# A change to a kernel

A Trainium2 kernel in raw Bass. Each change is traced through the code before it is run; then its result is given, and at the end why.

## The inputs

From the reference program:

~~~python
kernel_name = 'mk_decoder_preln_d1_seqx_r2_47ac77'
~~~

The reference program's inputs, by name, type and shape:

~~~text
x: float32 [16, 224, 512]
ctx_1024: float32 [16, 750, 512]
mask_1x1xSxS2_fk1: float32 [1, 1, 224, 750]
L0_attn_norm_w: float32 [512]
L0_attn_W_in: float32 [512, 2048]
L0_attn_conv_w: float32 [1024, 4]
L0_attn_conv_b: float32 [1024]
L0_attn_W_x: float32 [1024, 96]
L0_attn_W_dt: float32 [64, 1024]
L0_attn_b_dt: float32 [1024]
L0_attn_A_log: float32 [1024, 16]
L0_attn_D: float32 [1024]
L0_attn_W_out: float32 [1024, 512]
L0_xattn_Wq: float32 [512, 512]
L0_xattn_bq: float32 [512]
L0_xattn_Wk: float32 [512, 512]
L0_xattn_bk: float32 [512]
L0_xattn_Wv: float32 [512, 512]
L0_xattn_bv: float32 [512]
L0_xattn_Wo: float32 [512, 512]
L0_xattn_bo: float32 [512]
L0_ffn_w1: float32 [2048, 512]
L0_ffn_b1: float32 [2048]
L0_ffn_w2: float32 [512, 2048]
L0_ffn_b2: float32 [512]
~~~

## The kernel

This version passes the check below. Parts that the changes do not touch are left out, as marked.

~~~python
from contextlib import ExitStack
import numpy as np
import concourse.bass as bass
from concourse import mybir
P = 128
F32 = mybir.dt.float32
F32R = mybir.dt.float32r
ALU = mybir.AluOpType
ACT = mybir.ActivationFunctionType
AX_X = mybir.AxisListType.X
BANK = 512
EPS = 1e-5
# ... lines 13 to 54 left out
class Early:
    def __init__(self, mem, L, D, DI, R, N, KEYS, F, KC=125):
        TT, KD, M, FT = L // 2, D // P, DI // P, F // P
# ... lines 58 to 76 left out
        for name, shape, at, dtype in (
            ("x_0", [P, 4, D], place["keys0"], F32), ("x_1", [P, 4, D], place["hT"], F32),
            ("x_2", [P, 4, D], place["hT"] + 4 * row, F32), ("rows", [P, 4, D], place["v0"], F32),
            ("rowsT_hi", [P, KD, 4 * P], place["wq"], F32R), ("rowsT_lo", [P, KD, 4 * P], place["xt0"], F32R),
            *((f"{name}_w2_{i}", [P, D], at, dtype) for name, dtype in (("raw", F32), ("sign", F32R))
              for i, at in enumerate((place["keys0"] + 4 * row, place["v0"] + 4 * row, place["v0"] + 5 * row))),
# ... lines 83 to 95 left out
def mamba_phase(nc, t, x1_dram, bc_dram, du_dram, k_dram, v_dram, wsum, ident, shared, early):
    B, L, D = t["x"].shape
# ... lines 98 to 100 left out
    M = DI // P
# ... lines 102 to 110 left out
    PAIRS = M // 2
    SLOTS = G4 * M
# ... lines 113 to 119 left out
    KC = 125
    CHUNKS = t["ctxT"].shape[2] // KC
# ... lines 122 to 124 left out
    UNITS = 2 * CHUNKS
    OUTS = len(shared.kv_out)
    LAST = M - 2
# ... lines 128 to 131 left out
    with ExitStack() as stack:
# ... lines 133 to 167 left out
        S = mem.semaphores(
# ... lines 169 to 173 left out
            "tap", "conv", "z", "xs", "zs", "xd_ps", "xd", "bc", "dt_ps", "log_part", "square", "part",
# ... lines 175 to 185 left out
        def spaced(first, step):
            return [first + step * pair for pair in range(PAIRS)]
        FIRST = {
            "row_stats": [-65], "squares": [-60], "guess": [-58], "gains": [-54], "h": [-53], "hT": [-51], "keep_hT": [-50],
# ... lines 190 to 194 left out
        SECOND = {
            "load": [-20], "row_stats": [-16], "squares": [-15], "guess": [-14], "gains": [-13], "h": [-12], "hT": [-11],
            "keep_hT": [-10], "load_x": [-7, 1, 3, 5], "load_z": [-6, 2, 4, 6], "x": spaced(0, 2), "tap": spaced(1, 2),
# ... lines 198 to 201 left out
        LATER = {
            "load": [-68], "row_stats": [-64], "squares": [-60], "guess": [-58], "gains": [-54], "h": [-53], "hT": [-51],
            "keep_hT": [-50], "load_x": spaced(-52, 4), "load_z": spaced(-50, 4), "x": spaced(-49, 4), "tap": spaced(-48, 4),
# ... lines 205 to 220 left out
        for n, slot in enumerate(kv_slot):
# ... lines 222 to 225 left out
        bank_of = {}
        def products(g):
            return (G4 - 1) * (g // G4) + g % G4
        def in_unit(b, name, pair):
            if b == 0:
                return pair + (PAIRS if name == "z" else 0)
            return 2 * (PAIRS * b + pair) + (name == "z")
        of_unit = {in_unit(b, name, pair): (name, PAIRS * b + pair)
                   for b in range(B) for name in ("x", "z") for pair in range(PAIRS)}
        def rows(buffer):
            return buffer[:, 0:CHUNK].rearrange("p (q l) -> p q l", q=Q)
        def pair_of_tiles(name, b, pair):
            return work[:, bank_of[name, b, pair], 0:2 * L].rearrange("p (j l) -> p j l", j=2)
        def tensor_program():
            freed = [None] * BANKS
            turn = [0]
            def take_bank(unit, sem, value):
                bank = bank_of[unit] = turn[0] % BANKS
                turn[0] += 1
                if freed[bank] is not None:
                    pe.wait_ge(*freed[bank])
                freed[bank] = (S[sem], value)
                return bank
# ... lines 249 to 258 left out
            def transpose_h(b):
                pe.wait_ge(S["h"], 2 * (b + 1))
                for half in range(2):
                    bank = take_bank(("hT", b, half), "hT", 2 * b + half + 1)
                    for k in range(2 * half, 2 * half + 2):
                        for i in range(2):
                            col = (k % 2) * L + i * TT
                            mm = pe.transpose(work[:, bank, col:col + TT], h[:, i, k * P:(k + 1) * P],
                                              ident[0:TT, 0:TT])
                    mm.then_inc(S["hT_ps"], 1)
            def project(b, name, pair):
# ... lines 270 to 272 left out
                bank = take_bank((name, b, pair), "z" if name == "z" else "conv", PAIRS * b + pair + 1)
# ... lines 274 to 279 left out
            def x_dbl(b):
                bank = take_bank(("xd", b, 0), "bc", b + 1)
# ... lines 282 to 286 left out
            def dt_raw(b, pair):
                bank = take_bank(("dt", b, pair), "part", PAIRS * b + pair + 1)
# ... lines 289 to 294 left out
            def out_proj(b, i):
                bank = take_bank(("o", b, i), "sum", 2 * b + i + 1)
                pe.wait_ge(S["gated"], b + 1)
                if b == 0:
                    pe.wait_ge(S["w_out_in"], 16)
                for m in range(M):
                    if b == B - 1 and m == LAST:
                        pe.wait_ge(S["gated"], B + 1)
                    mm = pe.matmul(work[0:TT, bank, :], yT[b % 2][:, m, i * TT:(i + 1) * TT], w_out[:, m, :],
                                   start=(m == 0), stop=(m == M - 1))
                mm.then_inc(S["o_ps"], 1)
# ... lines 306 to 313 left out
            def project_kv(n):
                chunk, side, half = n // 4, n % 2, n % 4 // 2
                bank = take_bank(("kv", n), "kv", n + 1)
# ... lines 317 to 332 left out
            for slot in slots:
# ... lines 334 to 345 left out
                for b in range(B):
                    if slot - b * SLOTS in O_SLOTS:
                        out_proj(b, O_SLOTS.index(slot - b * SLOTS))
# ... lines 349 to 352 left out
        def scalar_program():
# ... lines 354 to 384 left out
            def keep_hT(b):
                if b:
                    act.wait_ge(S["z_ps"], PAIRS * b)
                for half in range(2):
                    act.wait_ge(S["hT_ps"], 2 * b + half + 1)
                    for j in range(2):
                        k = 2 * half + j
                        e = act.activation(hT[:, k, :], work[:, bank_of["hT", b, half], j * L:(j + 1) * L],
                                           ACT.Copy, scale=norm_w[:, k:k + 1])
                    e.then_inc(S["hT"], 1)
            def keep_kv(n):
                out, bank = kv_out[n % OUTS], bank_of["kv", n]
# ... lines 397 to 407 left out
            def last_tap(b, pair):
                bank = bank_of["x", b, pair]
                act.wait_ge(S["x_ps"], PAIRS * b + pair + 1)
# ... lines 411 to 417 left out
            def keep_z(b, pair):
                bank = bank_of["z", b, pair]
                act.wait_ge(S["z_ps"], PAIRS * b + pair + 1)
# ... lines 421 to 425 left out
            def silus_x(b):
                act.wait_ge(S["conv"], PAIRS * (b + 1))
# ... lines 428 to 432 left out
            def silus_z(b):
                act.wait_ge(S["z"], PAIRS * (b + 1))
# ... lines 435 to 437 left out
            def keep_xd(b):
                bank = bank_of["xd", b, 0]
                act.wait_ge(S["xd_ps"], b + 1)
                if b:
                    act.wait_ge(S["dt_ps"], PAIRS * b)
# ... lines 443 to 445 left out
            def softplus_parts(b, pair):
                n = PAIRS * b + pair
# ... lines 448 to 458 left out
            def softplus_log(b, pair):
                n = PAIRS * b + pair
                cols = slice(2 * pair, 2 * pair + 2)
                act.wait_ge(S["part"], n + 1)
# ... lines 463 to 474 left out
            def wait_for_room():
                for name, value in (("xd_ps", B), ("dt_ps", PAIRS * B), ("hT_ps", 2 * B), ("z_ps", PAIRS * B), ("dt", B),
                                    ("u", B), ("part", PAIRS * B), ("gated", B - 1), ("du_out", 16 * B),
# ... lines 478 to 509 left out
            for slot in slots:
# ... lines 511 to 528 left out
                for b, _ in due(slot, "keep_hT"):
                    keep_hT(b)
# ... lines 531 to 552 left out
        def vector_program():
# ... lines 554 to 564 left out
            def older_taps(b, pair):
                bank = bank_of["x", b, pair]
                dve.wait_ge(S["tap"], PAIRS * b + pair + 1)
# ... lines 568 to 578 left out
            def softplus_series(b, pair):
                cols = slice(2 * pair, 2 * pair + 2)
                series = pair_of_tiles("dt", b, pair)
                dve.wait_ge(S["square"], PAIRS * b + pair + 1)
# ... lines 583 to 585 left out
                dve.scalar_tensor_tensor(
                    out=dt[:, cols, :], in0=series, scalar=LOG1P_SMALL * (LOG1P_SMALL ** 2 / 3 - LOG1P_SMALL / 2 + 1),
                    in1=dt[:, cols, :], op0=ALU.min, op1=ALU.add).then_inc(S["part"], 1)
# ... lines 589 to 603 left out
            def add_y(turn_of):
                b, pair = turn_of // PAIRS, turn_of % PAIRS
# ... lines 606 to 610 left out
            def add_residual(b, i):
                bank = bank_of["o", b, i]
                dve.wait_ge(S["o_ps"], 2 * b + i + 1)
                dve.wait_ge(S["res"], b + 1)
                dve.tensor_tensor(xt[b % XS][:, i, :], xt[b % XS][:, i, :], work[0:TT, bank, :],
                                  ALU.add).then_inc(S["sum"], 1)
# ... lines 617 to 641 left out
            for slot in slots:
# ... lines 643 to 659 left out
                for b in range(B):
                    at = slot - b * SLOTS
                    if at - 3 in O_SLOTS:
                        add_residual(b, O_SLOTS.index(at - 3))
# ... lines 664 to 666 left out
        def gpsimd_program():
# ... lines 668 to 701 left out
            def softplus_sum(b):
                pool.wait_ge(S["part"], PAIRS * (b + 1))
                pool.wait_ge(S["log_part"], PAIRS * (b + 1))
# ... lines 705 to 710 left out
            def gate(b):
                pool.wait_ge(S["y"], PAIRS * (b + 1))
                pool.wait_ge(S["zs"], 2 * (b + 1))
                pool.tensor_tensor(yT[b % 2][:], yT[b % 2][:], zs[b % ZS][:], ALU.mult).then_inc(S["gated"], 1)
            def gate_last(tiles, pairs):
                b = B - 1
                pool.wait_ge(S["y"], PAIRS * b + pairs)
# ... lines 718 to 727 left out
            for slot in range(slots[0], ALL + 50):
# ... lines 729 to 743 left out
                if slot == ALL - 1:
                    gate_last(slice(0, LAST), PAIRS - 1)
                if slot == ALL + 4:
                    gate_last(slice(LAST, M), PAIRS)
                    rsqrt_of_next()
        def sync_program():
# ... lines 750 to 797 left out
            def load_ctx(chunk):
                if chunk >= 2:
                    sp.wait_ge(S["kv_ps"], 4 * (chunk - 1))
                b, first = chunk // (CHUNKS // 2), chunk % (CHUNKS // 2) * WIDE
# ... lines 802 to 816 left out
            for slot in slots:
# ... lines 818 to 832 left out
                for n in kept_at.get(slot - 1, ()):
                    store_kv(n)
                    if n % 4 == 3 and n // 4 + 2 < CHUNKS // 2 * B:
# ... lines 836 to 857 left out
def attention_phase(nc, t, x1_dram, x2_dram, k_dram, v_dram, mv_dram, mv2, row_mv, wsum, ident, shared, early, sps):
    B, D, KEYS = t["ctxT"].shape
# ... lines 860 to 862 left out
    HEADS = 16
    DH = D // HEADS
    GROUP = P // DH
    GROUPS = HEADS // GROUP
    SLOTS = HEADS
    KC = 125
    CHUNKS = KEYS // KC
    HALF = KEYS // 2
    PAIRS = CHUNKS // 2
    SCALE = float(DH) ** -0.5
    N_ALL = B * SLOTS
    assert KC * CHUNKS == KEYS and CHUNKS % 2 == 0 and 2 * L <= BANK
    pe, act, dve, pool, sp = nc.tensor, nc.scalar, nc.vector, nc.gpsimd, nc.sync
    with ExitStack() as stack:
        mem = Memory(nc, stack, "b_")
        wq, wo, bq, mask, ln, hT = (early[name] for name in ("wq", "wo", "bq", "mask", "ln", "hT"))
        bv = mem.sbuf("bv", [P, KD])
        bv_wide = mem.sbuf("bv_wide", [P, KD, TT])
        bo = mem.sbuf("bo", [P, D])
        stats1, mv1, var_eps, guess, tmp, rstd = (early[n] for n in ("stats", "mv", "var_eps", "guess", "tmp", "rstd"))
        keys = [early["keys0"], mem.sbuf("keys1", [P, GROUPS, KEYS])]
        q32 = [mem.sbuf(f"q32_{i}", [P, L]) for i in range(2)]
        v = [early["v0"], mem.sbuf("v1", [KC, CHUNKS, D])]
        xt = [early["xt0"], mem.sbuf("xt1", [TT, 2, D])]
        stats = mem.sbuf("stats", [TT, 2, 6])
        sc = [*(mem.sbuf(f"sc{i}", [TT, GROUP, KEYS]) for i in range(2)),
              mem.inside("sc2", [TT, GROUP, KEYS], shared.scores)]
        half_min = mem.sbuf("half_min", [TT, 2, GROUP])
        nmax = mem.sbuf("nmax", [TT, 3, GROUP])
        esum = mem.sbuf("esum", [TT, 2, HEADS])
        rsum = mem.sbuf("rsum", [TT, 2, GROUP])
        rwide = mem.sbuf("rwide", [TT, 2, GROUP, DH])
        pT = [mem.sbuf(f"pT{i}", [KC, 2, GROUP * CHUNKS, TT]) for i in range(2)]
        rb = mem.sbuf("rb", [P, L])
        oT = [mem.sbuf(f"oT{i}", [P, GROUPS, L]) for i in range(2)]
        x2_var, x2_guess, x2_tmp = (mem.sbuf(name, [TT, 2]) for name in ("x2_var", "x2_guess", "x2_tmp"))
        alpha2 = mem.sbuf("alpha2", [P, KD])
        diag = mem.sbuf("diag", [P, KD, P])
        ones = mem.sbuf("ones", [P, P])
        last_w2 = mem.arena("last_w2", [P, D])
        raw_w2 = [*(early[f"raw_w2_{i}"] for i in range(3)), mem.inside("raw_w2_3", [P, D], last_w2)]
        s2 = [*(early[f"sign_w2_{i}"] for i in range(3)), mem.inside("sign_w2_3", [P, D], last_w2, F32R)]
        alpha1, alpha2_row, b1, b2 = (early[name] for name in ("alpha1", "alpha2_row", "b1", "b2"))
        rows_in, rows, rowsT = early["x_0"], early["rows"], (early["rowsT_hi"], early["rowsT_lo"])
        F = t["w1"].shape[0]
# ... lines 908 to 914 stand in the diff
        ups = mem.psum("ups", [P, 2, BANK])
        S = mem.semaphores(
            "bv_in", "bo_in", "w1_in", "k0", "k1",
            "xin0", "xin1", "xout0", "xout1", "stats1", "row_var", "row_log", "row_guess", "rstd",
            "ln", "res", "unit", "hT", "q32", "v0", "v1", "bv", "bo",
            "s_ps", "ttr", "nmax", "exp", "t_ps", "pt_act", "pt_dve",
            "rwide", "rb", "pv", "oT", "x2", "x2_read", "stats", "stats_out", "dve_step", "pool_step",
            "x2_var", "x2_log", "x2_guess", "x2_rstd", "biases", "const", "alpha2", "alpha2_row", "s1", "mv_in0", "mv_in1",
            "rows_in", "w2_in", "w2", "rows", "rows_hi", "rows_lo", "f_ps")
        slots = range(-6, B * SLOTS + SLOTS // 2 + 4)
        unit_of, bank_of = {}, {}
        def buffer_of(block):
            return block % 3 if block < THREE else (block - THREE) % 2
        def used_by(block):
            return next((n for n in range(block - 1, -1, -1) if buffer_of(n) == buffer_of(block)), None)
        def loads(b):
            return b // 2 + b % 2
        def pairs_of(tile):
            return tile // PAIRS, tile % PAIRS
        def place(m, pair):
            first = m % 2 * 2 * CHUNKS + 4 * pair
            return pT[m // GROUP % 2][:, m // 2 % 2, first:first + 4, :]
        def transposed(tile):
            return tps[0:KC, tile % 2, 0:4 * TT].rearrange("p (c l) -> p c l", c=4)
        def tensor_program():
            freed = [None, None]
            count = [0]
            def take_bank(unit, sem, value):
                bank = bank_of[unit] = count[0] % 2
                count[0] += 1
                if freed[bank] is not None:
                    pe.wait_ge(*freed[bank])
                freed[bank] = (S[sem], value)
                return bank
# ... lines 949 to 952 left out
            def transpose_h(b, part):
                bank = take_bank(("hT", b, part), "hT", 2 * (b - 1) + part + 1)
                pe.wait_ge(S["ln"], b)
                for k2 in range(2):
                    for i in range(2):
                        mm = pe.transpose(ups[:, bank, k2 * L + i * TT:k2 * L + (i + 1) * TT],
                                          ln[:, i, (2 * part + k2) * P:(2 * part + k2 + 1) * P], ident[0:TT, 0:TT])
                signal(("hT", b, part), mm)
            def value_bias():
                bank = take_bank("bv", "bo", 1)
# ... lines 963 to 967 left out
            def project_q(b, g):
                G = b * GROUPS + g
                bank = take_bank(("q", G, 0), "q32", G + 1)
                if b:
                    pe.wait_ge(S["hT"], 2 * b)
                for k in range(KD):
                    mm = pe.matmul(ups[:, bank, 0:L], wq[:, k, g * P:(g + 1) * P], hT[:, k, :],
                                   start=(k == 0), stop=(k == KD - 1))
                signal(("q", G, 0), mm)
            def scores(n):
                G, i, half = n // GROUP, n // 2 % 2, n % 2
                b, g = G // GROUPS, G % GROUPS
                if b:
                    pe.wait_ge(S[f"k{b % 2}"], 16 * loads(b))
                pe.wait_ge(S["q32"], G + 1)
                if n:
                    pe.wait_ge(S["ttr"], GROUP * n)
                for j in range(GROUP):
                    rows = slice(j * DH, (j + 1) * DH)
                    mm = pe.matmul(sps[0:TT, j, 0:HALF], q32[G % 2][rows, i * TT:(i + 1) * TT],
                                   keys[b % 2][rows, g, half * HALF:(half + 1) * HALF], start=True, stop=True)
                mm.then_inc(S["s_ps"], 1)
            def transpose_p(m, pair):
                tile = m * PAIRS + pair
                pe.wait_ge(S["exp"], 2 * m + (1 if pair == 0 else 2))
                if tile >= 2:
                    n, before = pairs_of(tile - 2)
                    if before == 1:
                        pe.wait_ge(S["pt_dve"], n + 1)
                    else:
                        pe.wait_ge(S["pt_act"], 2 * n + before // 2 + 1)
                for c in range(4):
                    head, chunk = divmod(4 * pair + c, CHUNKS)
                    mm = pe.transpose(tps[0:KC, tile % 2, c * TT:(c + 1) * TT],
                                      sc[buffer_of(m // 2)][:, 2 * (m % 2) + head, chunk * KC:(chunk + 1) * KC],
                                      ident[0:TT, 0:TT])
                mm.then_inc(S["t_ps"], 1)
            def spread_sums(G):
                bank = take_bank(("r", G, 0), "rb", G + 1)
                pe.wait_ge(S["rwide"], G + 1)
                for i in range(2):
# ... lines 1009 to 1027 stand in the diff
                for g in range(GROUPS):
                    mm = pe.matmul(ups[0:TT, bank, :], oT[b % 2][:, g, i * TT:(i + 1) * TT], wo[:, g, :],
                                   start=(g == 0), stop=(g == GROUPS - 1))
                signal(("o", b, i), mm)
            def spread_alpha():
                bank = take_bank("alpha", "alpha2_row", 1)
                pe.wait_ge(S["const"], KD + 1)
                for k in range(KD):
                    mm = pe.matmul(ups[:, bank, k * P:(k + 1) * P], ones[:], diag[:, k, :], start=True, stop=True)
                signal("alpha", mm)
            def transpose_rows(k):
                bank = take_bank(("rows", k), "rows_lo", k + 1)
                pe.wait_ge(S["rows"], 1)
                for i in range(4):
                    mm = pe.transpose(ups[:, bank, i * P:(i + 1) * P], rows[:, i, k * P:(k + 1) * P], ident[:])
                signal(("rows", k), mm)
            def hidden(f):
                pe.wait_ge(S["s1"], KD)
                pe.wait_ge(S["rows_lo"], KD)
                pe.wait_ge(S["ttr"], GROUP * N_ALL)
                for k in range(KD):
                    for part in range(2):
                        mm = pe.matmul(sps[:, f, 0:T], shared.s1[:, k, f * P:(f + 1) * P], rowsT[part][:, k, :],
                                       start=(k == 0 and part == 0), stop=(k == KD - 1 and part == 1))
                mm.then_inc(S["f_ps"], 1)
            for slot in slots:
# ... lines 1054 to 1086 stand in the diff
                hidden(f)
            pe.wait_ge(S["f_ps"], 3)
        def scalar_program():
            def keep_hT(b, part):
                act.wait_ge(S["unit"], unit_of["hT", b, part])
                act.wait_ge(S["unit"], unit_of["q", b * GROUPS - 1, 0])
                act.activation(hT[:, 2 * part:2 * part + 2, :],
                               ups[:, bank_of["hT", b, part], 0:2 * L].rearrange("p (k l) -> p k l", k=2),
                               ACT.Copy).then_inc(S["hT"], 1)
            def guess_rsqrt(b):
                act.wait_ge(S["row_var"], b)
                act.activation(guess[:], var_eps[:], ACT.Ln).then_inc(S["row_log"], 1)
                act.wait_ge(S["row_log"], b)
                act.activation(guess[:], guess[:], ACT.Exp, scale=-0.5).then_inc(S["row_guess"], 1)
            def keep_q(G):
                g = G % GROUPS
                act.wait_ge(S["unit"], unit_of["q", G, 0])
                if G >= 2:
                    act.wait_ge(S["s_ps"], GROUP * (G - 1))
                act.activation(q32[G % 2][:], ups[:, bank_of["q", G, 0], 0:L], ACT.Identity, bias=bq[:, g:g + 1],
                               scale=SCALE).then_inc(S["q32"], 1)
            def exponential(n):
                block, j = n // GROUP, n % GROUP
                G = block // 2
                head = G % GROUPS * GROUP + j
                act.wait_ge(S["nmax"], block + 1)
                if G >= GROUPS:
                    act.wait_ge(S["rwide"], G - GROUPS + 1)
                scores = sc[buffer_of(block)][:, j, :]
                act.activation(scores, scores, ACT.Exp, scale=-1.0, bias=nmax[:, block % 3, j:j + 1],
                               accum_out=esum[:, block % 2, head:head + 1]).then_inc(S["exp"], 1)
            def keep_pT(m, pair):
                tile = m * PAIRS + pair
                act.wait_ge(S["t_ps"], tile + 1)
                if m >= 2 * GROUP:
                    act.wait_ge(S["pv"], m // GROUP - 1)
                act.activation(place(m, pair), transposed(tile), ACT.Copy).then_inc(S["pt_act"], 1)
            def keep_sums(G):
                act.wait_ge(S["unit"], unit_of["r", G, 0])
                if G:
                    act.wait_ge(S["oT"], G)
                act.activation(rb[:], ups[:, bank_of["r", G, 0], 0:L], ACT.Copy).then_inc(S["rb"], 1)
            def sign_w1(k, loaded):
                act.wait_ge(S["w1_in"], 16 * loaded)
                act.activation(shared.s1[:, k, :], shared.raw_1[:, k, :], ACT.Sign).then_inc(S["s1"], 1)
            def sign_w2(i):
                act.wait_ge(S["w2_in"], 16 * 4)
                act.activation(s2[i][:], raw_w2[i][:], ACT.Sign).then_inc(S["w2"], 1)
            def guess_rsqrt_x2(b):
                act.wait_ge(S["x2_var"], b + 1)
                act.activation(x2_guess[:], x2_var[:], ACT.Ln).then_inc(S["x2_log"], 1)
                act.wait_ge(S["x2_log"], b + 1)
                act.activation(x2_guess[:], x2_guess[:], ACT.Exp, scale=-0.5).then_inc(S["x2_guess"], 1)
            def keep_rows(k):
                act.wait_ge(S["unit"], unit_of["rows", k])
                act.wait_ge(S["unit"], unit_of["q", B * GROUPS - 1, 0])
                act.activation(rowsT[0][:, k, :], ups[:, bank_of["rows", k], :], ACT.Copy).then_inc(S["rows_hi"], 1)
            for slot in slots:
                before = 3 <= slot <= N_ALL + 2
                if slot - 3 * SLOTS in range(2):
                    sign_w1(2 + slot - 3 * SLOTS, 1)
                if slot - LAST - 14 in range(2):
# ... lines 1149 to 1180 stand in the diff
        def vector_program(steps):
            def stats_of_x1(b):
                dve.wait_ge(S[f"xin{b % 2}"], 16 * loads(b))
                for i in range(2):
                    steps.after(dve.bn_stats(stats1[:, i, :], xt[b % 2][:, i, :]))
                steps.settle()
                if b >= 2:
                    dve.wait_ge(S["ln"], b - 1)
                    dve.wait_ge(S["row_var"], b - 1)
                for i in range(2):
                    e = dve.bn_aggr(mv1[:, i, :], stats1[:, i, :])
                e.then_inc(S["stats1"], 1)
            def normalise(b):
                dve.wait_ge(S["stats1"], b)
                dve.wait_ge(S["rstd"], b)
                if b >= 2:
                    dve.wait_ge(S["unit"], unit_of["hT", b - 1, 1])
                for i in range(2):
                    e = dve.tensor_scalar(ln[:, i, :], xt[b % 2][:, i, :], mv1[:, i, 0:1], rstd[:, i:i + 1],
                                          ALU.subtract, ALU.mult)
                e.then_inc(S["ln"], 1)
            def widen_bv():
                dve.wait_ge(S["bv_in"], 16)
                dve.tensor_copy(bv_wide[:], bv[:].unsqueeze(2).broadcast_to([P, KD, TT])).then_inc(S["bv"], 1)
            def fold_bv():
                dve.wait_ge(S["unit"], unit_of["bv"])
                dve.wait_ge(S["bo_in"], 16)
                dve.tensor_tensor(bo[0:TT, :], bo[0:TT, :], ups[0:TT, bank_of["bv"], :], ALU.add).then_inc(S["bo"], 1)
            def negate_and_mask(n):
                block, half = n // 2, n % 2
                cols = slice(half * HALF, (half + 1) * HALF)
                dve.wait_ge(S["s_ps"], n + 1)
                if half == 0 and block:
                    dve.wait_ge(S["nmax"], block)
                if half == 0 and block >= 3:
                    dve.wait_ge(S["t_ps"], 2 * PAIRS * (used_by(block) + 1))
                for j in range(GROUP):
# ... lines 1218 to 1221 left out
                if half:
                    dve.wait_ge(S["ttr"], GROUP * (n + 1))
                    dve.tensor_tensor(nmax[:, block % 3, :], half_min[:, 0, :], half_min[:, 1, :],
                                      ALU.min).then_inc(S["nmax"], 1)
            def keep_pT(m):
                tile = m * PAIRS + 1
                dve.wait_ge(S["t_ps"], tile + 1)
                if m >= 2 * GROUP:
                    dve.wait_ge(S["pv"], m // GROUP - 1)
                dve.tensor_copy(place(m, 1), transposed(tile)).then_inc(S["pt_dve"], 1)
            def invert_sums(b, g):
                G = b * GROUPS + g
                dve.wait_ge(S["exp"], 2 * GROUP * (G + 1))
                if G:
                    dve.wait_ge(S["unit"], unit_of["r", G - 1, 0])
                steps.after(dve.reciprocal(rsum[:], esum[:, :, g * GROUP:(g + 1) * GROUP]))
                steps.settle()
                for i in range(2):
                    e = dve.tensor_copy(rwide[:, i], rsum[:, i, :].unsqueeze(2).broadcast_to([TT, GROUP, DH]))
                e.then_inc(S["rwide"], 1)
            def scale_o(b, g):
                G = b * GROUPS + g
                dve.wait_ge(S["pv"], G + 1)
                dve.wait_ge(S["rb"], G + 1)
                if b >= 2:
                    dve.wait_ge(S["unit"], unit_of["o", b - 2, 1])
                dve.tensor_tensor(oT[b % 2][:, g, :], ups[:, bank_of["pv", G, 0], 0:L], rb[:],
                                  ALU.mult).then_inc(S["oT"], 1)
            def add_residual(b, i):
                dve.wait_ge(S["unit"], unit_of["o", b, i])
                dve.wait_ge(S["res"], b + 1)
                dve.tensor_tensor(xt[b % 2][:, i, :], xt[b % 2][:, i, :], ups[0:TT, bank_of["o", b, i], :],
                                  ALU.add).then_inc(S["x2"], 1)
# ... lines 1255 to 1258 left out
                for i in range(2):
                    e = dve.bn_stats(stats[:, i, :], xt[b % 2][:, i, :])
                e.then_inc(S["x2_read"], 1)
                dve.wait_ge(S["x2_read"], b + 1)
                for i in range(2):
                    e = dve.bn_aggr(mv2[:, 2 * b + i, :], stats[:, i, :])
                e.then_inc(S["stats"], 1)
            def scales():
                dve.tensor_scalar(alpha1[:], wsum[:, 0:FT], 1.0 / D, None, ALU.mult)
                dve.tensor_reduce(alpha2[:], wsum[:, FT:].rearrange("p (r c) -> p r c", c=F // D), AX_X,
                                  ALU.add).then_inc(S["alpha2"], 1)
                dve.wait_ge(S["alpha2"], 1)
                for k in range(KD):
                    dve.tensor_scalar(diag[:, k, :], ident[:], alpha2[:, k:k + 1], 1.0 / F, ALU.mult,
                                      ALU.mult).then_inc(S["const"], 1)
                dve.memset(ones[:], 1.0).then_inc(S["const"], 1)
            def keep_alpha():
                dve.wait_ge(S["unit"], unit_of["alpha"])
                dve.tensor_copy(alpha2_row[:], ups[:, bank_of["alpha"], 0:D]).then_inc(S["alpha2_row"], 1)
            def normalise_rows():
                dve.wait_ge(S["rows_in"], 16)
                dve.wait_ge(S["mv_in0"], 16)
                dve.wait_ge(S["pv"], GROUPS * (B - 1))
                for i in range(4):
                    e = dve.tensor_scalar(rows[:, i, :], rows_in[:, i, :], row_mv[:, i, 0:1], row_mv[:, i, 1:2],
                                          ALU.subtract, ALU.mult)
                e.then_inc(S["rows"], 1)
            def split_rows(k):
                dve.wait_ge(S["rows_hi"], k + 1)
                dve.wait_ge(S["unit"], unit_of["hT", B - 1, 1])
                dve.wait_ge(S["xout0"], 16 * (B // 2))
                dve.tensor_tensor(rowsT[1][:, k, :], ups[:, bank_of["rows", k], :], rowsT[0][:, k, :].bitcast(F32),
                                  ALU.subtract).then_inc(S["rows_lo"], 1)
            for slot in slots:
# ... lines 1293 to 1308 stand in the diff
                    at = slot - b * SLOTS
                    if at == -6 and b:
                        stats_of_x1(b)
                    if at == -5 and b:
                        normalise(b)
                    if 6 <= at < 6 + SLOTS and (at - 6) % 4 == 0:
                        invert_sums(b, (at - 6) // 4)
                    if at == SLOTS + 8:
                        row_stats(b)
                if before:
# ... lines 1319 to 1328 stand in the diff
                    split_rows(ROWS_AT.index(slot))
        def gpsimd_program():
            steps = Steps(pool, S["pool_step"])
            def rsqrt_of_rows(b):
                pool.wait_ge(S["stats1"], b)
                if b >= 2:
                    pool.wait_ge(S["row_guess"], b - 1)
                pool.tensor_scalar(var_eps[:], mv1[:, :, 1], EPS, None, ALU.add).then_inc(S["row_var"], 1)
                pool.wait_ge(S["row_guess"], b)
                pool.wait_ge(S["row_var"], b)
                if b >= 2:
                    pool.wait_ge(S["ln"], b - 1)
                newton_rsqrt(steps, rstd[:], guess[:], var_eps[:], tmp[:]).then_inc(S["rstd"], 1)
            def rsqrt_of_x2(b):
                pool.wait_ge(S["stats"], b + 1)
                if b:
                    pool.wait_ge(S["x2_guess"], b)
                pool.tensor_scalar(x2_var[:], mv2[:, 2 * b:2 * b + 2, 1], EPS, None, ALU.add).then_inc(S["x2_var"], 1)
                pool.wait_ge(S["x2_guess"], b + 1)
                pool.wait_ge(S["x2_var"], b + 1)
                newton_rsqrt(steps, mv2[:, 2 * b:2 * b + 2, 1], x2_guess[:], x2_var[:], x2_tmp[:]).then_inc(S["x2_rstd"], 1)
            def add_bo(b):
                if b:
                    pool.wait_ge(S["ln"], b)
                else:
                    pool.wait_ge(S["bo"], 1)
                for i in range(2):
                    e = pool.tensor_tensor(xt[b % 2][:, i, :], xt[b % 2][:, i, :], bo[0:TT, :], ALU.add)
                e.then_inc(S["res"], 1)
            for slot in slots:
                for b in range(B):
                    at = slot - b * SLOTS
                    if at == -6 and b:
                        rsqrt_of_rows(b)
# ... lines 1363 to 1366 left out
        def sync_program():
# ... lines 1368 to 1383 left out
            def load_v(b):
                if b >= 2:
                    sp.wait_ge(S["pv"], GROUPS * (b - 1))
                sp.dma_start(v[b % 2][:], v_dram[b].rearrange("(c p) d -> p c d", p=KC)).then_inc(S[f"v{b % 2}"], 16)
            def load_w1(half):
                if half == 0:
                    sp.wait_ge(S["t_ps"], 2 * PAIRS * THREE)
# ... lines 1391 to 1402 left out
            def load_w2():
                sp.wait_ge(S["pv"], GROUPS * (B - 1))
                for i in range(4):
                    sp.dma_start(raw_w2[i][:], t["w2T"][i * P:(i + 1) * P, :]).then_inc(S["w2_in"], 16)
            ready = (B - 1) * L // P
            for slot in slots:
                if slot == 2 * SLOTS:
                    load_w1(1)
                if slot == LAST + 9:
                    load_w1(0)
                if slot == LAST - SLOTS:
                    load_mv(0, 4, "mv_in0")
                if slot == LAST + 4:
                    load_rows()
                    load_w2()
                if slot == LAST + 12:
                    load_mv(4, ready, "mv_in1")
# ... lines 1420 to 1444 left out
def ffn_phase(nc, t, x2_dram, mv_dram, out, row_mv, ident, shared, early, first_s2, stored, sps):
    B, L, D = x2_dram.shape
# ... lines 1447 to 1455 left out
    with ExitStack() as stack:
# ... lines 1457 to 1472 left out
        S = mem.semaphores(
            *(f"w2_{a}" for a in range(1, KD)), "xin0", "xin1", "xin2", "xout0", "xout1", "xout2", "mv_in", "sign", "ln", "res", "h_ps", "h_hi", "h_lo", "f_ps", "gelu", "g_hi", "g_lo", "o_ps", "o_tile", "prod", "sum", "sum_dve")
# ... lines 1475 to 1480 left out
        ready = (B - 1) * L // P
        def tensor_program():
            def transpose_h(c, k):
                pe.wait_ge(S["ln"], c)
                if (c - 1) * KD + k:
                    pe.wait_ge(S["h_lo"], (c - 1) * KD + k)
                for i in range(TILES):
                    mm = pe.transpose(tps[:, i * P:(i + 1) * P], ln[:, i, k * P:(k + 1) * P], ident[:])
                mm.then_inc(S["h_ps"], 1)
            def hidden(n):
# ... lines 1491 to 1495 left out
                for k in range(KD):
                    for part in range(2):
                        mm = pe.matmul(fps[:, n % 3, 0:T], s1[:, k, f * P:(f + 1) * P], hT[c % 2][part][:, k, :],
                                       start=(k == 0 and part == 0), stop=(k == KD - 1 and part == 1))
                mm.then_inc(S["f_ps"], 1)
            def second(n):
# ... lines 1502 to 1505 left out
                for i in range(TILES):
                    if f == 0 and c:
                        pe.wait_ge(S["prod"], TILES * (c - 1) + i + 1)
                    for part in range(2):
                        mm = pe.matmul(ops[:, i, :], gT[n % (LAG + 1)][part][:, i * P:(i + 1) * P], s2[f],
                                       start=(f == 0 and part == 0), stop=(f == FT - 1 and part == 1))
# ... lines 1512 to 1515 left out
            def last_second():
                pe.wait_ge(S["g_lo"], ALL)
                for i in range(TILES):
                    for n in range(ALL - LAG, ALL):
                        for part in range(2):
                            mm = pe.matmul(ops[:, i, :], gT[n % (LAG + 1)][part][:, i * P:(i + 1) * P], s2[n % FT],
                                           start=False, stop=(n == ALL - 1 and part == 1))
# ... lines 1523 to 1534 left out
        def loads(c):
            return c // 3 + (c % 3 > 0)
# ... lines 1537 to 1571 left out
        def vector_program():
            def normalise(c):
                dve.wait_ge(S[f"xin{c % 3}"], 16 * loads(c))
# ... lines 1575 to 1642 left out
        def sync_program():
# ... lines 1644 to 1650 left out
            def load_mv():
                sp.wait_ge(stored["stats_out"], 16 * B)
                sp.dma_start(row_mv[:, ready:, :], mv_dram.rearrange("b l c -> (b l) c").rearrange("(n p) c -> p n c", p=P)
                             [:, ready:, :]).then_inc(S["mv_in"], 16)
# ... lines 1655 to 1686 left out
    B, L, D = t["x"].shape
# ... lines 1688 to 1735 left out
~~~

## The check

Each version is built for the chip and then run in the instruction-level simulator with its race detector on. The run must end, and the outputs must be finite and agree with the reference within bounds. A version can fail by a data race, a semaphore race, a deadlock, NaN or inf, wrong values, a read of memory that it has not written, or a refusal by the build. The simulator fills memory that was never written with NaN and refuses most reads of bytes that still belong to an earlier tile.

## Change 1, to the kernel above

~~~diff
--- before.py
+++ after.py
@@ -908,7 +908,8 @@
         FT = F // P
         T = 4 * P
         LAST = (B - 1) * SLOTS
-        ROWS_AT = (LAST + 12, LAST + 13, LAST + 16, LAST + 17)
+        ROWS_AT = (LAST + 13, LAST + 14, LAST + 17, LAST + 18)
+        Q_AT = (-2, 1, 5, 9)
         THREE = LAST // 2 + 3
         assert THREE % 3 == 0 and (GROUP * KEYS <= 2 * F)
         tps = mem.psum("tps", [P, 2, BANK])
@@ -1009,19 +1010,22 @@
                     mm = pe.matmul(ups[:, bank, i * TT:(i + 1) * TT], rwide[:, i].rearrange("p j d -> p (j d)"),
                                    ident[0:TT, 0:TT], start=True, stop=True)
                 signal(("r", G, 0), mm)
-            def weigh_v(b, g):
+            def weigh_v(b, g, part):
                 G = b * GROUPS + g
-                bank = take_bank(("pv", G, 0), "oT", G + 1)
-                pe.wait_ge(S["pt_act"], 2 * GROUP * (G + 1))
-                pe.wait_ge(S["pt_dve"], GROUP * (G + 1))
-                if b:
-                    pe.wait_ge(S[f"v{b % 2}"], 16 * loads(b))
-                for c in range(CHUNKS):
+                if part == 0:
+                    take_bank(("pv", G, 0), "oT", G + 1)
+                    pe.wait_ge(S["pt_act"], 2 * GROUP * (G + 1))
+                    pe.wait_ge(S["pt_dve"], GROUP * (G + 1))
+                    if b:
+                        pe.wait_ge(S[f"v{b % 2}"], 16 * loads(b))
+                bank = bank_of["pv", G, 0]
+                for c in range(part * CHUNKS // 2, (part + 1) * CHUNKS // 2):
                     for j in range(GROUP):
                         mm = pe.matmul(ups[j * DH:(j + 1) * DH, bank, 0:L],
                                        v[b % 2][:, c, (g * GROUP + j) * DH:(g * GROUP + j + 1) * DH],
                                        pT[G % 2][:, :, j * CHUNKS + c, :], start=(c == 0), stop=(c == CHUNKS - 1))
-                mm.then_inc(S["pv"], 1)
+                if part:
+                    mm.then_inc(S["pv"], 1)
             def out_proj(b, i):
                 bank = take_bank(("o", b, i), "x2", 2 * b + i + 1)
                 pe.wait_ge(S["oT"], GROUPS * (b + 1))
@@ -1054,33 +1058,29 @@
                 before = 3 <= slot <= N_ALL + 2
                 if slot == 3:
                     value_bias()
-                if slot == 8:
+                if slot == 6:
                     spread_alpha()
                 if 0 <= slot < N_ALL:
                     scores(slot)
                 if before:
-                    transpose_p(slot - 3, 0)
+                    for pair in range(PAIRS):
+                        transpose_p(slot - 3, pair)
                 for b in range(B):
                     at = slot - b * SLOTS
-                    if -3 <= at < -3 + SLOTS and (at + 3) % 4 == 0:
-                        project_q(b, (at + 3) // 4)
-                    if 7 <= at < 7 + SLOTS and (at - 7) % 4 == 0:
-                        weigh_v(b, (at - 7) // 4)
-                if before:
-                    transpose_p(slot - 3, 1)
+                    if at in Q_AT:
+                        project_q(b, Q_AT.index(at))
+                    if at == -3 and b:
+                        transpose_h(b, 0)
+                        transpose_h(b, 1)
+                    if at - SLOTS - 6 in range(2):
+                        out_proj(b, at - SLOTS - 6)
                 for b in range(B):
                     at = slot - b * SLOTS
-                    if at == -4 and b:
-                        transpose_h(b, 0)
-                        transpose_h(b, 1)
-                    if 7 <= at < 7 + SLOTS and (at - 7) % 4 == 0:
-                        spread_sums(b * GROUPS + (at - 7) // 4)
-                    if at == SLOTS + 4:
-                        out_proj(b, 0)
-                    if at == SLOTS + 6:
-                        out_proj(b, 1)
-                if before:
-                    transpose_p(slot - 3, 2)
+                    for part in range(2):
+                        if 7 <= at - part < 7 + SLOTS and (at - part - 7) % 4 == 0:
+                            weigh_v(b, (at - part - 7) // 4, part)
+                    if 8 <= at < 8 + SLOTS and (at - 8) % 4 == 0:
+                        spread_sums(b * GROUPS + (at - 8) // 4)
                 if slot in ROWS_AT:
                     transpose_rows(ROWS_AT.index(slot))
             for f in range(3):
@@ -1149,32 +1149,30 @@
                     sign_w1(slot - LAST - 14, 2)
                 if slot - LAST - 10 in range(4):
                     sign_w2(slot - LAST - 10)
-                ready = 1 <= slot <= N_ALL
+                ready = 2 <= slot <= N_ALL + 1
+                for b in range(B):
+                    at = slot - b * SLOTS
+                    if at - 1 in Q_AT:
+                        keep_q(b * GROUPS + Q_AT.index(at - 1))
+                    if at == -2 and b:
+                        keep_hT(b, 0)
+                        keep_hT(b, 1)
+                    if 9 <= at < 9 + SLOTS and (at - 9) % 4 == 0:
+                        keep_sums(b * GROUPS + (at - 9) // 4)
+                if ready:
+                    exponential(2 * slot - 4)
                 if before:
                     keep_pT(slot - 3, 0)
-                if ready and slot % 2 == 0:
-                    exponential(2 * slot - 2)
-                for b in range(B):
-                    at = slot - b * SLOTS
-                    if -3 <= at < -3 + SLOTS and (at + 3) % 4 == 0:
-                        keep_q(b * GROUPS + (at + 3) // 4)
                 for b in range(B):
                     at = slot - b * SLOTS
                     if at == -5 and b:
                         guess_rsqrt(b)
-                    if at == -4 and b:
-                        keep_hT(b, 0)
-                        keep_hT(b, 1)
-                    if 7 <= at < 7 + SLOTS and (at - 7) % 4 == 0:
-                        keep_sums(b * GROUPS + (at - 7) // 4)
                     if at == SLOTS + 9:
                         guess_rsqrt_x2(b)
                 if ready:
-                    exponential(2 * slot - 1 - slot % 2)
+                    exponential(2 * slot - 3)
                 if before:
                     keep_pT(slot - 3, 2)
-                if ready and slot % 2:
-                    exponential(2 * slot - 1)
                 if slot in ROWS_AT:
                     keep_rows(ROWS_AT.index(slot))
             act.preload_act_table_set("gelu_and_others")
@@ -1293,16 +1291,16 @@
                 before = 3 <= slot <= N_ALL + 2
                 if slot == 2:
                     widen_bv()
-                if slot == 6:
+                if slot == 4:
                     scales()
-                if slot == 9:
+                if slot == 7:
                     keep_alpha()
                 if slot == 5:
                     fold_bv()
                 for b in range(B):
                     at = slot - b * SLOTS
-                    if 8 <= at < 8 + SLOTS and (at - 8) % 4 == 0:
-                        scale_o(b, (at - 8) // 4)
+                    if 9 <= at < 9 + SLOTS and (at - 9) % 4 == 0:
+                        scale_o(b, (at - 9) // 4)
                 if 0 <= slot < N_ALL:
                     negate_and_mask(slot)
                 for b in range(B):
@@ -1319,10 +1317,8 @@
                     keep_pT(slot - 3)
                 for b in range(B):
                     at = slot - b * SLOTS
-                    if at == SLOTS + 4:
-                        add_residual(b, 0)
-                    if at == SLOTS + 6:
-                        add_residual(b, 1)
+                    if at - SLOTS - 6 in range(2):
+                        add_residual(b, at - SLOTS - 6)
                 if slot == LAST + 10:
                     normalise_rows()
                 if slot in ROWS_AT:
~~~

### Trace

1. Hunks in diff order.
- `ROWS_AT` moves to LAST+13, 14, 17, 18, and `Q_AT = (-2, 1, 5, 9)` is new. They index `ups` banks and the rows and q units.
- `weigh_v` is split into `part` 0 and 1. It touches `ups`, `oT`, `pv`, `pt_act`, `pt_dve`, `v` and `pT`.
- PE slot body: `spread_alpha` goes from 8 to 6 and all three `transpose_p` run together. The first q moves from -3 to -2, `transpose_h` from -4 to -3, `out_proj` from +4/+6 to +6/+7, and `spread_sums` to 8.
- ACT slot body: `keep_q` runs one slot after its projection, `keep_hT` at -2, `keep_sums` at 9. Exponentials are `2*slot-4` and `2*slot-3` for slots 2..N_ALL+1.
- DVE: `scales` at 4, `keep_alpha` at 7, `scale_o` at 9, residuals at SLOTS+6 and +7.

2. Sizes. `KD` groups of `P` fill one 512 bank, so D=512, DH=32, GROUP=4, GROUPS=4 and SLOTS=16. The old code called pairs 0, 1, 2, so PAIRS=3 and CHUNKS=6. `range(PAIRS)` therefore makes the same three calls as before.

3. Exponential range. Slot 2 gives n=0,1; slot 3 gives 2,3; slot N_ALL+1 gives 2·N_ALL-2 and 2·N_ALL-1, so each n occurs once and in order. At slot s the block is (s-2)//2, whose `nmax` comes from `negate_and_mask` at slot s-1 (s even) or s-2 (s odd). `transpose_p(s-3, .)` waits `exp` for at most 2(s-3)+2 = 2s-4, reached at the end of ACT slot s-1. At slot 3 this is 2, met by slot 2.

4. Do three back-to-back transposes overrun the two `tps` banks? For m, pair 0 waits `pt_dve` ≥ m (DVE, previous slot). Pair 1 waits `pt_act` ≥ 2m (ACT, previous slot). Pair 2 waits `pt_act` ≥ 2m+1, which is `keep_pT(m, 0)` in the same ACT slot. Ahead of that, ACT has only `keep_q`, `keep_hT`, `keep_sums` and an exponential, each fed by earlier PE or DVE slots. Every tile waits for the reader of its own bank, so no overlap arises.

5. Score buffers. With two buffers (block ≥ THREE+2), DVE at slot 2·block waits `t_ps` ≥ 6(block-1). That includes m=2·block-3, transposed in PE slot 2·block. Is that a cycle? PE first does `scores(2*block)`, needing `ttr` of the previous slot, with its `q32` kept and its keys loaded earlier. The transposes then need ACT `keep_pT(m, 0)`, behind an exponential needing `nmax` ≥ block, finished in DVE slot 2·block-1. `scale_o` stands ahead in DVE only on odd slots. No cycle. `nmax[:, block % 3]` is rewritten only after the same `t_ps` wait, which implies the old block's exponentials finished.

6. `esum`: G's exponentials end at slot 4G+5, and `invert_sums` at 4G+6 waits `exp` ≥ 8(G+1). It waits for unit r of G-1, issued at PE slot 4G+4. The later overwrite is held by `rwide` ≥ G-GROUPS+1.

7. `ups` banks, first trips. q0 (slot -2, bank 0), q1 (slot 1, bank 1), bv (slot 3, bank 0, waits `q32` ≥ 1), q2 (slot 5, bank 1, waits `q32` ≥ 2, kept at ACT slot 2). Alpha (slot 6, bank 0) waits `bo` ≥ 1 from DVE slot 5 and `const` ≥ 5 from DVE slot 4. pv0 (slot 7, bank 1) waits `q32` ≥ 3, ACT slot 6. r0 (slot 8, bank 0) waits `alpha2_row`, DVE slot 7, fed by PE slot 6. q3 (slot 9, bank 1) waits `oT` ≥ 1.

8. Can q3 at slot 9 close a circle? `oT` comes from `scale_o` first in DVE slot 9, needing `pv` and `rb`. `rb` comes from `keep_sums` in ACT slot 9, needing unit r0 from PE slot 8 and placed before the exponentials. PE's slot 9 transposes need ACT `keep_pT(6, 0)`, behind that `keep_sums`. Nothing in the chain needs q3.

9. Middle period, slots relative to b: 0 r(b-1,2); 1 q1; 3 pv(b-1,3); 4 r(b-1,3); 5 q2; 6 o0; 7 o1, pv(b,0); 8 r; 9 q3; 11 pv; 12 r; 13 h0, h1; 14 q(b+1,0); 15 pv. Sixteen units, so parity repeats. Each waits for the unit two back.
- o0 waits `rb` (ACT slot 5) and all `oT` (DVE slot 5).
- o1 waits `q32` (ACT 6). pv(b,0) waits `x2` of o0 (DVE 6), and r at 8 waits `x2` of o1 (DVE 7).
- h0 waits `oT` (DVE 13), h1 waits `rb` (ACT 13), and `ln` comes from `normalise` at 11.
- q at 14 waits both `hT`, written by ACT slot 14 before `keep_pT`; `keep_hT` also waits the last q of the old batch, issued at 9.
- r at 16 waits `q32` from ACT slot 15.
All producers stand at earlier slots, or earlier in their queue than anything needing the waiter.

10. q timing. `scores(16b)` needs `q32` kept at -1; scores 4, 8, 12 need slots 2, 6, 10. Overwriting `q32[G % 2]` waits `s_ps` ≥ 4(G-1); for G=4b at slot 16b-1 that is 16b-4, reached already.

11. Split `weigh_v`. Part 0 covers c 0..2, part 1 covers 3..5, since `part * CHUNKS // 2` gives 0, 3, 6. Does another unit take a bank between them? Gaps are 7-8, 11-12, 15-16, 19-20; in the second slot of each, no q, h, o or rows unit precedes part 1. `bank_of["pv", G, 0]` is set by part 0. `start` occurs only at c=0 and each j owns one 32-partition quadrant, so clearing bits (the Trainium skill, PSUM page: zero region is bank × written quadrants) leaves other groups alone. Transposes and scores between the parts write `tps` and `sps`. `pv` is incremented once, after c=5, and matmuls complete in program order per the Trainium skill's TensorE page.

12. `pv` is now one slot later. `pT` reuse for m=4G at slot 4G+3 waits `pv` ≥ G-1; pv(G-2) ends at slot 4G. `load_w2` and `normalise_rows` wait `pv` ≥ 4(B-1), reached in PE slot LAST+4, so overlays on `v0` and `keys0` stay guarded. That PE slot uses keys and values loaded earlier.

13. Last batch: 12 r1; 13 rows0; 14 rows1; 15 pv2; 16 r2; 17 rows2; 18 rows3; 19 pv3; 20 r3; 22 o0; 23 o1. rows0 waits `oT` from DVE slot 13; pv2 waits `rows_lo` 1 (DVE 13, after `rows_hi` in ACT 13). r2 waits `rows_lo` 2, rows2 waits `oT` (DVE 17), rows3 waits `rb`, pv3 and r3 wait `rows_lo` 3 and 4. `rowsT[0]` over `wq` waits the last q unit, issued at LAST+9.

14. Residuals at 22 and 23 still precede `row_stats` at 24. The SP and Pool placement lines left out are unchanged; the `xt` path seen still goes through `x2` and `res`. `scales` at slot 4 reads `wsum` and `ident`, produced before this phase, and `diag` and `ones` have their own storage; the placement of `alpha1` is left out.

15. No new operand or shape appears. The riskiest new access is the pv accumulation held open over two slots; it closes by `freed[bank] = (S[sem], value)` with `oT`, since no unit is taken before part 1. The riskiest wait is q at 9, closed by `keep_sums` preceding the exponentials. No fault was found, so the forecast is a pass, with remaining doubt in the omitted lines.

Verdict before the run: it passes the check (chance of passing: 90 in 100).

### Result

The version passed the check. It also gave the right result on a Trainium2 chip.

## Why change 1 passed

A near version deadlocked:

~~~text
DeadlockException: Deadlock detected!
simulate(): machine quiescent with 24 timeline(s) still parked — deadlock:
  core 0 I-19396: parked on SemWait { wait: SyncWait { sync_type: semaphore, id: 133, ant_name: Some("b_oT"), wait_mode: sem_ge_imm, wait_value: Some(1), wait_reg: None }, receive_overhead_ns: 12 }
  core 0 I-28489: parked on SemWait { wait: SyncWait { sync_type: semaphore, id: 116, ant_name: Some("b_unit"), wait_mode: sem_ge_imm, wait_value: Some(6), wait_reg: None }, receive_overhead_ns: 8 }
[cut]
~~~

From that version to this one:

~~~diff
--- before.py
+++ after.py
@@ -1059,5 +1059,5 @@
                 if slot == 3:
                     value_bias()
-                if slot == 8:
+                if slot == 6:
                     spread_alpha()
                 if 0 <= slot < N_ALL:
@@ -1292,7 +1292,7 @@
                 if slot == 2:
                     widen_bv()
-                if slot == 6:
+                if slot == 4:
                     scales()
-                if slot == 9:
+                if slot == 7:
                     keep_alpha()
                 if slot == 5:
~~~

The unit `("r", G, 0)` must not fall in the bank held by `("pv", G, 0)`. That bank is freed only by `oT`, and `scale_o` needs `rb`, which needs the spread sums. The two banks alternate, so nothing may take a bank between pv and r of one group.

With `if slot == 6: spread_alpha()` the first units are q0 bank 0, q1 bank 1, bv 0, q2 1, alpha 0, pv0 1, r0 0. So for its bank r0 waits only for `alpha2_row`. `keep_alpha` at slot 7 supplies it before `scale_o` at 9.

In the near version alpha is taken at slot 8, between pv0 (slot 7, bank 0) and r0 (slot 8). Alpha gets bank 1 and r0 gets bank 0, where `freed` asks for `oT` ≥ 1. The message shows this `b_oT` wait for 1. The `b_unit` wait for 6 is likely `keep_sums(0)`: q0, q1, bv, q2, alpha, r0 count to six, while pv signals its own semaphore. `scale_o` cannot run without `rb`, so the circle closes.

The first hunk is the one that removes the circle. With alpha at 6 and `keep_alpha` still at 9, r0 would wait for `alpha2_row` from DVE slot 9, where `keep_alpha` stands before `scale_o`, so by the code that wait is also met (not run). The rule comes from the code and fits the message.

The trace in hindsight. Step 7 decided it: it placed alpha in bank 0, pv0 in bank 1 and r0 in bank 0 waiting `alpha2_row` from slot 7. Step 8 then carried `rb` and `oT` through slot 9 without a circle. Steps 9 and 13 keep pv and r adjacent in the later batches. One detail of step 4 is too narrow: ahead of `keep_pT(m, 0)` ACT also has `sign_w1` and `sign_w2` in a few slots, which wait for DMA loads, so "only" is not exact. The conclusion of that step stands.

Step 15 ranks the risks weakly. It names the open accumulation and q3, while the tight place is pv to r; even the near version's alpha between the parts would leave pv's bank alone. Steps 14 and 15 leaned on lines left out. The pass settles the simulated schedule for the omitted SP and Pool parts, and the chip run gave the right result.

To carry over. When units are moved among banks handed out in turn, list the bank order again and check that a unit whose result is needed to free a bank does not itself draw that bank. Check one-off units such as `spread_alpha` as well as the periodic ones, and that the reader freeing the bank stands before the dependent work in its queue.
